# A change to a kernel

A Trainium2 kernel in raw Bass. Each change is traced through the code before it is run; then its result is given, and at the end why.

## The inputs

From the reference program:

~~~python
kernel_name = 'mk_adj_resnorm_d4_adj_r2_585aa7'
~~~

The reference program's inputs, by name, type and shape:

~~~text
x: float32 [128, 128, 128]
adj: float32 [128, 128, 128]
nodemask: float32 [128, 128]
L1_gnn_weight: float32 [5, 128, 128]
L1_gnn_w_ih: float32 [384, 128]
L1_gnn_w_hh: float32 [384, 128]
L1_gnn_b_ih: float32 [384]
L1_gnn_b_hh: float32 [384]
L2_gnn_W: float32 [128, 128]
L2_gnn_b: float32 [128]
L3_gnn_W_rel: float32 [128, 128]
L3_gnn_b_rel: float32 [128]
L3_gnn_W_root: float32 [128, 128]
L3_gnn_ln_gamma: float32 [128]
L3_gnn_ln_beta: float32 [128]
~~~

## The kernel

This version passes the check below. Parts that the changes do not touch are left out, as marked.

~~~python
from contextlib import ExitStack
import concourse.bass as bass
from concourse import mybir
F32 = mybir.dt.float32
F16 = mybir.dt.float16
I32 = mybir.dt.int32
ALU = mybir.AluOpType
ACT = mybir.ActivationFunctionType
AX = mybir.AxisListType
P = 128
C = 4
G = 4
W = C * P
BG = G * C
EPS = 1e-5
TINY_SQ = 1e-30
ATANH_MAX = 1.0 - 1e-7
BALL_MAX = 1.0 - 0.004
SERIES_BELOW = 0.25
SCALE_EXP = 8
PRE_IN, PRE_ART, PRE_XT, PRE_MM, PRE_BALL, PRE_V, PRE_LN, PRE_X1, PRE_X1T = 0, 4, 6, 7, 11, 12, 15, 16, 18
PRE_DINV = 11
POST_V2, POST_LN2, POST_X2, POST_X2T, POST_H, POST_Y = 0, 4, 5, 6, 6, 8
POST_LN3, POST_X3, POST_H3, POST_AGG, POST_CONV, POST_LN4, POST_OUT = 12, 13, 14, 15, 17, 21, 23
ART_STEPS = 20
BALL_STEPS = 2
LN_STEPS = 8
LN3_STEPS = 11
def build(nc, x, adj, nodemask, weight, w_ih, w_hh, b_ih, b_hh, w2, b2, w_rel, b_rel, w_root, gamma, beta, out):
    NB = x.shape[0] // BG
    L = weight.shape[0]
    S = L * G
    SN = S - G
    LOOP0, LOOP1 = 2, NB - 2
    with ExitStack() as ctx:
        def sb(name, shape, dt=F32):
            return ctx.enter_context(nc.sbuf_tensor(name, shape, dt))
        def pb(name, dt=F32):
            return ctx.enter_context(nc.psum_tensor(name, [P, 2048 // mybir.dt.size(dt)], dt))
        def sem(name):
            return ctx.enter_context(nc.semaphore(name))
        def sems(name, n):
            return [sem(f"{name}{i}") for i in range(n)]
        ident = sb("ident", [P, P])
        ident16 = sb("ident16", [P, P], F16)
        offdiag = sb("offdiag", [P, P])
        half16 = sb("half16", [P, 2, BG])
        w_hh_n = sb("w_hh_n", [P, 3, P])
        v_hi = sb("v_hi", [P, L, 3, P], F16)
# ... lines 50 to 74 left out
        v1 = sb("v1", [P, G, C, P])
        x1_pre = sb("x1_pre", [P, G, C, P])
        act_junk = sb("act_junk", [P, C, P], F16)
        sumsq = sb("sumsq", [P, BG])
        art = sb("art", [P, 12, BG])
        tan_scale = sb("tan_scale", [P, BG])
# ... lines 81 to 86 left out
        st1, st2, st3, st4 = (sb(f"st{i}", [P, BG, 6]) for i in range(1, 5))
        ln1, ln2, ln4 = (sb(f"ln{i}", [P, 9, BG]) for i in (1, 2, 4))
        ln3 = sb("ln3", [P, 11, BG])
        linked = sb("linked", [P, G, W], F16)
        n_first = sb("n_first", [P, G, 2, C, P], F16)
# ... lines 92 to 133 left out
        adjT_mid_in, adjT_post_in, x1_post_in = sems("adjT_mid_in", G), sems("adjT_post_in", G), sems("x1_post_in", G)
# ... lines 135 to 154 left out
        def ge(eng, s, value):
            if not isinstance(value, int) or value > 0:
                eng.wait_ge(s, value)
        def live(batch):
            return not isinstance(batch, int) or 0 <= batch < NB
        def due(b, t, first, ahead):
            for g in range(G):
                if (first + g) % S == t:
                    batch = b + ahead - (first + g) // S
                    if live(batch):
                        yield batch, g
        def due_batch(b, t, first, ahead):
            batch = b + ahead - first // S
            return [batch] if first % S == t and live(batch) else []
        def earlier(b, t, back):
            batch, slot = (b, t - back) if t >= back else (b - 1, t - back + S)
            return [(batch, slot)] if live(batch) else []
        def following(b, t):
            batch, slot = (b, t + 1) if t < S - 1 else (b + 1, 0)
            return [(batch, slot)] if live(batch) else []
        def run(eng, slot):
            for b in range(-1, LOOP0):
                for t in range(S):
                    slot(b, t)
            with eng.Fori(LOOP0, LOOP1) as b:
                for t in range(S):
                    slot(b, t)
            for b in range(LOOP1, NB + 2):
                for t in range(S):
                    slot(b, t)
        def graphs(row):
            return row[:, :].unsqueeze(1).broadcast_to([P, C, P])
        def columns(small, g):
            return small[:, C * g:C * g + C].unsqueeze(2).broadcast_to([P, C, P])
        def col(small, g, c):
            return small[:, C * g + c:C * g + c + 1]
        RSTD, SHIFT, VAR, NEG_MEAN = 6, 7, 5, 3
        def ln_dve(dve, st, ln, step, steps, batch, st_done, eps=EPS):
            me, mo, qe, qo = st[:, :, 1], st[:, :, 4], st[:, :, 2], st[:, :, 5]
            ge(dve, st_done, G * batch + G)
            dve.tensor_tensor(ln[:, 0], me, mo, ALU.add).then_inc(step, 1)
            dve.tensor_tensor(ln[:, 1], me, mo, ALU.subtract).then_inc(step, 1)
            dve.tensor_tensor(ln[:, 2], qe, qo, ALU.add).then_inc(step, 1)
            ge(dve, step, steps * batch + 2)
            dve.tensor_tensor(ln[:, 3], ln[:, 1], ln[:, 1], ALU.mult).then_inc(step, 1)
            ge(dve, step, steps * batch + 4)
            dve.scalar_tensor_tensor(out=ln[:, 4], in0=ln[:, 3], scalar=P / 4.0, in1=ln[:, 2],
                                     op0=ALU.mult, op1=ALU.add).then_inc(step, 1)
            ge(dve, step, steps * batch + 5)
            dve.tensor_scalar(ln[:, VAR], ln[:, 4], 1.0 / P, None, ALU.mult).then_inc(step, 1)
            ge(dve, step, steps * batch + 6)
            dve.tensor_scalar(ln[:, 8], ln[:, VAR], eps, None, ALU.add).then_inc(step, 1)
            dve.tensor_scalar(ln[:, NEG_MEAN], ln[:, 0], -0.5, None, ALU.mult).then_inc(step, 1)
        def ln_pool(pool, ln, step, steps, batch, g, powered, done):
            part = slice(C * g, C * g + C)
            ge(pool, step, steps * (batch + 1))
            pool.tensor_tensor(ln[:, RSTD, part], ln[:, 8, part], half16[:, 1, part], ALU.pow).then_inc(powered, 1)
            ge(pool, powered, G * batch + g + 1)
            pool.tensor_tensor(ln[:, SHIFT, part], ln[:, NEG_MEAN, part], ln[:, RSTD, part], ALU.mult).then_inc(done, 1)
        SET_MASK, SET_W2, SET_V = 4, 5, 9
        block = ctx.enter_context(nc.Block())
        @block.sync
        def _(sp):
            def load_x(at, g):
                src = x[bass.ds(at, C), :, :].rearrange("c n d -> n c d")
                sp.dma_start(x_in[:, g], src).then_inc(x_loaded[g], 16)
            def load_adj(at, g):
                src = adj[bass.ds(at, C), :, :].rearrange("c i j -> i c j")
                sp.dma_start(adj_in[:, g], src).then_inc(adj_loaded[g], 16)
# ... lines 224 to 243 left out
            def counts(*values):
                return [v if isinstance(v, int) else sp.compute_val(v) for v in values]
            def slot(b, t):
# ... lines 247 to 251 left out
                if t == 5 and live(b):
# ... lines 253 to 256 left out
                    for g in range(G):
                        x1_there, = counts(G * b + g + 1)
                        ge(sp, x1_ready, x1_there)
                        sp.dma_start(x1_post[:, g], x1_pre[:, g]).then_inc(x1_post_in[g], 16)
                if t >= S - G - 1 and t < S - 1 and live(b + 2):
                    g = t - (S - G - 1)
# ... lines 263 to 285 left out
        def _(pool):
            pool.memset(ident[:, :], 0.0).then_inc(s_const, 1)
            pool.memset(ident16[:, :], 0.0).then_inc(s_const, 1)
            pool.memset(offdiag[:, :], 1.0).then_inc(s_const, 1)
            pool.memset(half16[:, 0], 0.5).then_inc(s_const, 1)
            pool.memset(half16[:, 1], -0.5).then_inc(s_const, 1)
            pool.wait_ge(s_const, 5)
            for tile, fill in ((ident, 1.0), (ident16, 1.0), (offdiag, 0.0)):
# ... lines 294 to 296 left out
            def slot(b, t):
                for m, u in earlier(b, t, 2):
                    if u < SN:
                        ge(pool, hh_ready, SN * m + u + 1)
                        pool.tensor_tensor(hl_st[:, u % G], h_st[:, u % G], hh_st[:, u % G], ALU.subtract)\
                            .then_inc(hl_ready, 1)
                for m, u in earlier(b, t, 1):
                    h_old = h_first if u < G else h_st
                    ge(pool, cand_ready, S * m + u + 1)
                    pool.tensor_tensor(d_s[:, u % 2], h_old[:, u % G], c_s[:, u % 2], ALU.subtract).then_inc(d_ready, 1)
                for first, ahead, ln, step, steps, powered, ready in (
                        (PRE_LN, 1, ln1, ln1_step, LN_STEPS, ln1_pow, ln1_ready),
                        (POST_LN2, -1, ln2, ln2_step, LN_STEPS, ln2_pow, ln2_ready),
                        (POST_LN3, -1, ln3, ln3_step, LN3_STEPS, ln3_pow, ln3_ready),
                        (POST_LN4, -1, ln4, ln4_step, LN_STEPS, ln4_pow, ln4_ready)):
                    for m, g in due(b, t, first + 1, ahead):
                        ln_pool(pool, ln, step, steps, m, g, powered, ready)
                for q, g in due(b, t, POST_H + 1, -1):
                    ge(pool, dinv_post_done, q + 1)
                    ge(pool, h2b_done, G * q + g + 1)
                    pool.tensor_tensor(h2[:, g % 2], h2[:, g % 2], columns(dinv_post, g), ALU.mult)\
                        .then_inc(h2s_ready, 1)
                for q, g in due(b, t, POST_H3 + 1, -1):
                    ge(pool, h3g_done, G * q + g + 1)
                    pool.tensor_tensor(h3[:, g % 2], h3[:, g % 2], graphs(beta_row), ALU.add).then_inc(h3_ready, 1)
                for q, g in due(b, t, POST_LN3 + 1, -1):
                    part = slice(C * g, C * g + C)
                    pool.tensor_tensor(ln3[:, 10, part], ln3[:, 9, part], half16[:, 1, part], ALU.pow)\
                        .then_inc(ln3_factor, 1)
                for p, g in due(b, t, PRE_IN + 1, 1):
                    part = slice(C * g, C * g + C)
                    ge(pool, art_max, G * p + g + 1)
                    pool.tensor_tensor(art[:, 1, part], art[:, 0, part], half16[:, 0, part], ALU.pow).then_inc(art_norm, 1)
                for p, g in due(b, t, PRE_MM + 1, 1):
                    part = slice(C * g, C * g + C)
                    ge(pool, ball_max, G * p + g + 1)
                    pool.tensor_tensor(ball[:, 1, part], ball[:, 0, part], half16[:, 0, part], ALU.pow)\
                        .then_inc(ball_norm, 1)
                for p, g in due(b, t, PRE_DINV, 1):
                    part = slice(C * g, C * g + C)
                    ge(pool, degree_done, G * p + g + 1)
                    ge(pool, dinv_mid_done, p)
                    pool.tensor_tensor(dinv_pre[:, part], degree[:, part], half16[:, 1, part], ALU.pow)\
                        .then_inc(dinv_pre_done, 1)
                for p, g in due(b, t, PRE_X1 + 1, 1):
                    ge(pool, n_first_hi, G * p + g + 1)
                    pool.tensor_tensor(n_first[:, g, 1], x1_pre[:, g], n_first[:, g, 0], ALU.subtract)\
                        .then_inc(n_first_lo, 1)
                for p, g in due(b, t, PRE_IN, 1):
                    ge(pool, adj_loaded[g], 16 * (p + 1))
                    ge(pool, degree_done, G * p + g - 1)
                    pool.tensor_tensor(adj_off[:, g % 2], adj_in[:, g], graphs(offdiag), ALU.mult)\
                        .then_inc(adj_off_done, 1)
                for p, g in due(b, t, PRE_XT, 1):
# ... lines 351 to 360 left out
        def _(act):
            act.wait_ge(s_set_pe, 1)
            act.activation(w_ihT[:, :, :].rearrange("p k c -> p (k c)"), p_hn[:, 0:3 * P], ACT.Copy).then_inc(s_set_act, 1)
            act.wait_ge(s_set_pe, 2)
            act.activation(weightT[:, 0:W], p_r[:, :], ACT.Copy).then_inc(s_set_act, 1)
            act.wait_ge(s_set_pe, 3)
            act.activation(weightT[:, W:L * P], p_in[:, 0:L * P - W], ACT.Copy).then_inc(s_set_act, 1)
            act.wait_ge(s_set_pe, 4)
            act.activation(maskT[:, :], p_z[:, 0:P], ACT.Copy).then_inc(s_set_act, 1)
            act.wait_ge(s_set_pe, 5)
            act.activation(w2T[:, :], p_z[:, P:2 * P], ACT.Copy).then_inc(s_set_act, 1)
            for k in range(3):
                act.wait_ge(s_set_pe, 6 + k)
                act.activation(vT[:, k, 0:W], (p_hn, p_r, p_in)[k][:, :], ACT.Copy).then_inc(s_set_act, 1)
            act.wait_ge(s_set_pe, 9)
            act.activation(vT[:, :, W:L * P], p_agg[:, 0:3 * P].rearrange("p (k c) -> p k c", k=3), ACT.Copy)\
                .then_inc(s_set_act, 1)
            for l in range(L + 1):
                act.wait_ge(s_set_pe, 10 + l)
                hi = v_hi[:, l] if l < L else u_hi[:, :, :]
                act.activation(hi, (p_a, p_b)[l % 2][:, 0:3 * P].rearrange("p (k c) -> p k c", k=3), ACT.Copy)\
                    .then_inc(s_set_act, 1)
            def apply(dst, src, ln, g, done):
                for c in range(C):
                    last = act.activation(dst[:, g, c], src[:, g, c], ACT.Identity, bias=col(ln[:, SHIFT], g, c),
                                          scale=col(ln[:, RSTD], g, c))
                last.then_inc(done, 1)
            def slot(b, t):
# ... lines 389 to 392 left out
                for m, u in following(b, t):
                    ge(act, agg_ps, S * m + u + 1)
                    act.activation(agg_hi[:, u % 2], p_agg[:, :], ACT.Copy).then_inc(agg_hi_ready, 1)
                for p, g in due(b, t, PRE_X1T, 1):
                    ge(act, x1T_ps, G * p + g + 1)
                    act.activation(h_first[:, g], p_a[:, :], ACT.Copy).then_inc(h_first_ready, 1)
                    act.activation(hh_first[:, g], p_a[:, :], ACT.Copy).then_inc(hh_first_ready, 1)
                for p, g in due(b, t, PRE_MM, 1):
                    ge(act, sup_ps, G * p + g + 1)
                    act.activation(v1[:, g], p_a[:, :].rearrange("p (c d) -> p c d", c=C), ACT.Copy)\
                        .then_inc(sup_ready, 1)
                for q, g in due(b, t, POST_X2T, -1):
                    ge(act, x2T_ps, G * q + g + 1)
                    ge(act, h2_ps, G * q + g - 1)
                    act.activation(x2T[:, g % 2], p_b[:, :], ACT.Copy).then_inc(x2T_ready, 1)
                if live(b):
                    ge(act, gates_ps, 4 * (S * b + t) + 4)
                    ge(act, zd_done, S * b + t - 1)
                    act.activation(z_s[:, t % 2], p_z[:, :], ACT.Sigmoid, bias=bias_rz[:, 1:2], scale=down[:, 1:2])\
                        .then_inc(z_ready, 1)
                    ge(act, t2_done, S * b + t + 1)
                    ge(act, h_done, S * b + t - 1)
                    act.activation(c_s[:, t % 2], t_s[:, t % 2], ACT.Tanh, bias=bi[:, 2:3], scale=down[:, 2:3])\
                        .then_inc(cand_ready, 1)
                for p, g in due(b, t, PRE_IN, 1):
                    ge(act, adjT_ps, G * p + g + 1)
                    ge(act, adjT_mid_in[g], 16 * p)
                    act.activation(adjT_pre[:, g].rearrange("p c i -> p (c i)"), p_a[:, :], ACT.Copy)\
                        .then_inc(adjT_ready, 1)
                for q, g in due(b, t, POST_AGG, -1):
                    ge(act, h3T_ps, G * q + g + 1)
                    ge(act, conv_ps, G * q + g - 1)
                    act.activation(h3T[:, g % 2], p_a[:, :], ACT.Copy).then_inc(h3T_ready, 1)
                    ge(act, agg3_ps, G * q + g + 1)
                    act.activation(agg3[:, g % 2], p_b[:, :], ACT.Copy).then_inc(agg3_ready, 1)
                for p, g in due(b, t, PRE_X1, 1):
                    ge(act, ln1_ready, G * p + g + 1)
                    ge(act, x1_post_in[g], 16 * p)
                    apply(x1_pre, v1, ln1, g, x1_ready)
                    ge(act, x1_ready, G * p + g + 1)
                    act.activation(n_first[:, g, 0], x1_pre[:, g], ACT.Copy).then_inc(n_first_hi, 1)
                for m, u in earlier(b, t, 1):
                    if u < SN:
                        ge(act, h_done, S * m + u + 1)
                        act.activation(hh_st[:, u % G], h_st[:, u % G], ACT.Copy).then_inc(hh_ready, 1)
                for q, g in due(b, t, POST_X2, -1):
                    ge(act, ln2_ready, G * q + g + 1)
                    apply(res, res, ln2, g, x2_ready)
                for q, g in due(b, t, POST_X3, -1):
                    ge(act, ln3_ready, G * q + g + 1)
                    apply(res, res, ln3, g, x3_ready)
                for p in due_batch(b, t, PRE_ART + 1, 1):
                    ge(act, art_step, ART_STEPS * p + 5)
                    act.activation(art[:, 8], art[:, 7], ACT.Ln).then_inc(art_ln_done, 1)
                for p in due_batch(b, t, PRE_BALL, 1):
                    ge(act, ball_norm, G * (p + 1))
                    act.activation(ball[:, 2], ball[:, 1], ACT.Tanh).then_inc(ball_tanh, 1)
                for p, g in due(b, t, PRE_IN, 1):
                    ge(act, x_loaded[g], 16 * (p + 1))
                    ge(act, sumsq_done, G * p + g)
                    for c in range(C):
                        last = act.activation(act_junk[:, c], x_in[:, g, c], ACT.Square, accum_out=col(sumsq, g, c))
                    last.then_inc(sumsq_done, 1)
                for p, g in due(b, t, PRE_MM, 1):
                    ge(act, sup_ready, G * p + g + 1)
                    ge(act, sup_sq_done, G * p + g)
                    for c in range(C):
                        last = act.activation(act_junk[:, c], v1[:, g, c], ACT.Square, accum_out=col(sup_sq, g, c))
                    last.then_inc(sup_sq_done, 1)
            run(act, slot)
        @block.vector
        def _(dve):
# ... lines 465 to 475 left out
            down_i, up_i = down[:, :].bitcast(I32), up[:, :].bitcast(I32)
            dve.tensor_scalar(down_i, up_i, 0x7F800000, None, ALU.bitwise_and).then_inc(s_set_dve, 1)
            dve.wait_ge(s_set_dve, 5)
            dve.tensor_scalar(up_i, down_i, -1.0, float((254 + SCALE_EXP) << 23), ALU.mult, ALU.add).then_inc(s_set_dve, 1)
            dve.wait_ge(s_set_dve, 6)
            dve.tensor_scalar(down_i, up_i, -1.0, float(254 << 23), ALU.mult, ALU.add).then_inc(s_set_dve, 1)
            for k in range(3):
                dve.tensor_scalar(vT[:, k], vT[:, k], up[:, k:k + 1], None, ALU.mult).then_inc(s_set_dve, 1)
                dve.tensor_scalar(w_hh_n[:, k], w_hh_n[:, k], up[:, k:k + 1], None, ALU.mult).then_inc(s_set_dve, 1)
            dve.wait_ge(s_w[3], 16)
            dve.wait_ge(s_w[4], 16)
            dve.tensor_tensor(bias_rz[:, :], bi[:, :], bh[:, :], ALU.add).then_inc(s_set_dve, 1)
            dve.tensor_tensor(bias_hn[:, :], bh[:, 2:3], up[:, 2:3], ALU.mult).then_inc(s_set_dve, 1)
            for k, tile in ((8, w_rel_s), (9, w_root_s), (10, b_rel_row)):
                dve.wait_ge(s_w[k], 16)
                dve.tensor_scalar(tile[:, :], tile[:, :], 0.5, None, ALU.mult).then_inc(s_half, 1)
            for l in range(L + 1):
                dve.wait_ge(s_set_act, 10 + l)
# ... lines 494 to 496 left out
            def bn(src, g, st, done, src_done, value):
                ge(dve, src_done, value)
                for c in range(C):
                    last = dve.bn_stats(st[:, C * g + c], src[:, g, c])
                last.then_inc(done, 1)
            def art_steps(p):
                k0 = ART_STEPS * p
                def ts(dst, src, wait, a, c_, oa, ob=ALU.bypass):
                    ge(dve, art_step, k0 + wait)
                    dve.tensor_scalar(dst, src, a, c_, oa, ob).then_inc(art_step, 1)
                def tt(dst, i0, i1, wait, op):
                    ge(dve, art_step, k0 + wait)
                    dve.tensor_tensor(dst, i0, i1, op).then_inc(art_step, 1)
                return k0, ts, tt
            def slot(b, t):
                n = S * b + t
                if live(b):
                    ge(dve, r_ready, n + 1)
                    dve.scalar_tensor_tensor(out=t_s[:, t % 2], in0=p_hn[:, :], scalar=bias_hn[:, 0:1],
                                             in1=r_s[:, t % 2], op0=ALU.add, op1=ALU.mult).then_inc(t_done, 1)
                for m, u in following(b, t):
                    ge(dve, agg_hi_ready, S * m + u + 1)
                    dve.tensor_tensor(agg_lo[:, u % 2], p_agg[:, :], agg_hi[:, u % 2], ALU.subtract)\
                        .then_inc(agg_lo_ready, 1)
                if live(b):
                    ge(dve, gates_ps, 4 * n + 3)
                    ge(dve, t_done, n + 1)
                    dve.tensor_tensor(t_s[:, t % 2], p_in[:, :], t_s[:, t % 2], ALU.add).then_inc(t2_done, 1)
                for p, g in due(b, t, PRE_IN + 1, 1):
                    part = slice(C * g, C * g + C)
                    ge(dve, sumsq_done, G * p + g + 1)
                    dve.tensor_scalar(art[:, 0, part], sumsq[:, part], TINY_SQ, None, ALU.max).then_inc(art_max, 1)
                for p, g in due(b, t, PRE_MM + 1, 1):
                    part = slice(C * g, C * g + C)
                    ge(dve, sup_sq_done, G * p + g + 1)
                    dve.tensor_scalar(ball[:, 0, part], sup_sq[:, part], TINY_SQ, None, ALU.max).then_inc(ball_max, 1)
                for q, g in due(b, t, POST_CONV, -1):
                    ge(dve, conv_ps, G * q + g + 1)
                    ge(dve, out_stored[g], 16 * q)
                    dve.tensor_tensor(v4[:, g], p_b[:, :].rearrange("p (c d) -> p c d", c=C), graphs(b_rel_row),
                                      ALU.add).then_inc(conv_done, 1)
                for m, u in earlier(b, t, 1):
                    ge(dve, z_ready, S * m + u + 1)
                    ge(dve, d_ready, S * m + u + 1)
                    dve.tensor_tensor(d_s[:, u % 2], z_s[:, u % 2], d_s[:, u % 2], ALU.mult).then_inc(zd_done, 1)
                    ge(dve, zd_done, S * m + u + 1)
                    if u < G:
                        ge(dve, hT_ps, G * (m - 1) + u + 1)
                    dve.tensor_tensor(h_st[:, u % G], c_s[:, u % 2], d_s[:, u % 2], ALU.add).then_inc(h_done, 1)
                if live(b) and 2 <= t < SN + 2:
                    u = t - 2
                    ge(dve, nt_ps, SN * b + u + 1)
                    dve.tensor_copy(n_st[:, u % G].rearrange("p s c d -> p (s c d)"), p_nt[:, :]).then_inc(n_ready, 1)
                for q, g in due(b, t, POST_CONV, -1):
                    ge(dve, conv_done, G * q + g + 1)
                    dve.scalar_tensor_tensor(out=v4[:, g], in0=v4[:, g], scalar=0.0, in1=res[:, g],
                                             op0=ALU.max, op1=ALU.add).then_inc(v4_done, 1)
                    bn(v4, g, st4, st4_done, v4_done, G * q + g + 1)
                for q, g in due(b, t, POST_H, -1):
                    ge(dve, h2_ps, G * q + g + 1)
                    ge(dve, y_ps, G * q + g - 1)
                    dve.tensor_tensor(h2[:, g % 2], p_b[:, :].rearrange("p (c d) -> p c d", c=C), graphs(b2_row), ALU.add)\
                        .then_inc(h2b_done, 1)
                for p in due_batch(b, t, PRE_ART + 1, 1):
                    k0, ts, tt = art_steps(p)
                    ge(dve, art_norm, G * (p + 1))
                    ts(art[:, 2], art[:, 1], 0, ATANH_MAX, None, ALU.min)
                    ts(art[:, 3], art[:, 2], 1, 1.0, None, ALU.add)
                    ts(art[:, 4], art[:, 2], 2, -1.0, 1.0, ALU.mult, ALU.add)
                    ge(dve, art_step, k0 + 3)
                    dve.reciprocal(art[:, 5], art[:, 4]).then_inc(art_step, 1)
                    tt(art[:, 7], art[:, 3], art[:, 5], 4, ALU.mult)
                    ge(dve, art_step, k0 + 5)
                    dve.reciprocal(art[:, 6], art[:, 1]).then_inc(art_step, 1)
                    tt(art[:, 3], art[:, 2], art[:, 2], 6, ALU.mult)
                    ts(art[:, 4], art[:, 3], 7, 1.0 / 15, None, ALU.mult)
                    for i, k in enumerate((13, 11, 9, 7, 5, 3)):
                        ge(dve, art_step, k0 + 8 + i)
                        dve.scalar_tensor_tensor(out=art[:, 4], in0=art[:, 4], scalar=1.0 / k, in1=art[:, 3],
                                                 op0=ALU.add, op1=ALU.mult).then_inc(art_step, 1)
                    ts(art[:, 5], art[:, 4], 14, 1.0, None, ALU.add)
                    ts(art[:, 10], art[:, 2], 15, SERIES_BELOW, None, ALU.is_lt)
                for p in due_batch(b, t, PRE_ART + 2, 1):
                    k0, ts, tt = art_steps(p)
                    ge(dve, art_ln_done, p + 1)
                    ge(dve, art_step, k0 + 16)
                    dve.scalar_tensor_tensor(out=art[:, 9], in0=art[:, 8], scalar=0.5, in1=art[:, 6],
                                             op0=ALU.mult, op1=ALU.mult).then_inc(art_step, 1)
                    tt(art[:, 11], art[:, 5], art[:, 9], 17, ALU.subtract)
                    tt(art[:, 11], art[:, 11], art[:, 10], 18, ALU.mult)
                    tt(tan_scale[:, :], art[:, 11], art[:, 9], 19, ALU.add)
                for p in due_batch(b, t, PRE_BALL + 1, 1):
                    k0 = BALL_STEPS * p
                    ge(dve, ball_norm, G * (p + 1))
                    dve.reciprocal(ball[:, 3], ball[:, 1]).then_inc(ball_step, 1)
                    ge(dve, ball_tanh, p + 1)
                    ge(dve, ball_step, k0 + 1)
                    dve.scalar_tensor_tensor(out=ball[:, 3], in0=ball[:, 2], scalar=BALL_MAX, in1=ball[:, 3],
                                             op0=ALU.min, op1=ALU.mult).then_inc(ball_step, 1)
                for p, g in due(b, t, PRE_V, 1):
                    ge(dve, ball_step, BALL_STEPS * (p + 1))
                    for c in range(C):
                        last = dve.scalar_tensor_tensor(out=v1[:, g, c], in0=v1[:, g, c], scalar=col(ball[:, 3], g, c),
                                                        in1=x_in[:, g, c], op0=ALU.mult, op1=ALU.add)
                    last.then_inc(v1_done, 1)
                    bn(v1, g, st1, st1_done, v1_done, G * p + g + 1)
                for q, g in due(b, t, POST_H3, -1):
                    ge(dve, x3_ready, G * q + g + 1)
                    ge(dve, ln3_factor, G * q + g + 1)
                    ge(dve, agg3_ps, G * q + g - 1)
                    for c in range(C):
                        last = dve.scalar_tensor_tensor(out=h3[:, g % 2, c], in0=res[:, g, c], scalar=col(ln3[:, 10], g, c),
                                                        in1=gamma_row[:, :], op0=ALU.mult, op1=ALU.mult)
                    last.then_inc(h3g_done, 1)
                for q, g in due(b, t, POST_OUT, -1):
                    ge(dve, ln4_ready, G * q + g + 1)
                    for c in range(C):
                        last = dve.tensor_scalar(v4[:, g, c], v4[:, g, c], col(ln4[:, RSTD], g, c),
                                                 col(ln4[:, SHIFT], g, c), ALU.mult, ALU.add)
                    last.then_inc(out_ready, 1)
                if t == PRE_ART - 1:
                    if live(b - 1):
                        ge(dve, dinv_mid_done, b)
                        ge(dve, v3_done, G * (b - 1))
                        dve.tensor_copy(dinv_post[:, :], dinv_mid[:, :])\
                            .then_inc(dinv_post_done, 1)
                    if live(b):
                        ge(dve, dinv_pre_done, G * (b + 1))
                        ge(dve, dinv_post_done, b)
                        dve.tensor_copy(dinv_mid[:, :], dinv_pre[:, :])\
                            .then_inc(dinv_mid_done, 1)
                for q in due_batch(b, t, POST_LN2, -1):
                    ln_dve(dve, st2, ln2, ln2_step, LN_STEPS, q, st2_done)
                for q in due_batch(b, t, POST_LN4, -1):
                    ln_dve(dve, st4, ln4, ln4_step, LN_STEPS, q, st4_done, EPS / 4)
                for p in due_batch(b, t, PRE_LN, 1):
                    ln_dve(dve, st1, ln1, ln1_step, LN_STEPS, p, st1_done)
                for q in due_batch(b, t, POST_LN3, -1):
                    ln_dve(dve, st3, ln3, ln3_step, LN3_STEPS, q, st3_done)
                    k0 = LN3_STEPS * q
                    ge(dve, ln3_step, k0 + 7)
                    dve.reciprocal(ln3[:, 9], ln3[:, 8]).then_inc(ln3_step, 1)
                    ge(dve, ln3_step, k0 + 9)
                    dve.tensor_tensor(ln3[:, 9], ln3[:, 9], ln3[:, VAR], ALU.mult).then_inc(ln3_step, 1)
                    ge(dve, ln3_step, k0 + 10)
                    dve.tensor_scalar(ln3[:, 9], ln3[:, 9], EPS, None, ALU.add).then_inc(ln3_step, 1)
                for p, g in due(b, t, PRE_IN, 1):
                    if g == 0:
                        ge(dve, dinv_pre_done, G * p)
                    ge(dve, adj_off_done, G * p + g + 1)
                    dve.tensor_reduce(degree[:, C * g:C * g + C], adj_off[:, g % 2], AX.X, ALU.add)\
                        .then_inc(degree_done, 1)
                if t >= S - G and live(b + 1):
                    g = t - (S - G)
                    ge(dve, agg_ps, S * b + t + 1)
                    ge(dve, adj_loaded[g], 16 * (b + 2))
                    dve.tensor_scalar(linked[:, g], adj_in[:, g].rearrange("p c j -> p (c j)"), 0.0, None,
                                      ALU.not_equal).then_inc(linked_ready, 1)
                for q, g in due(b, t, POST_Y, -1):
                    ge(dve, y_ps, G * q + g + 1)
                    for c in range(C):
                        last = dve.scalar_tensor_tensor(out=res[:, g, c], in0=p_a[:, P * c:P * c + P],
                                                        scalar=col(dinv_post, g, c), in1=res[:, g, c],
                                                        op0=ALU.mult, op1=ALU.add)
                    last.then_inc(v3_done, 1)
                    bn(res, g, st3, st3_done, v3_done, G * q + g + 1)
                for q, g in due(b, t, POST_V2, -1):
                    ge(dve, hT_ps, G * q + g + 1)
                    ge(dve, mask_in, 16 * (q + 1))
                    ge(dve, x1_post_in[g], 16 * (q + 1))
                    for c in range(C):
                        last = dve.scalar_tensor_tensor(out=res[:, g, c], in0=p_b[:, P * c:P * c + P],
# ... lines 669 to 674 left out
        def _(pe):
            def turn(dst, src, n, identity=ident):
                for k in range(n):
                    last = pe.transpose(dst[:, P * k:P * k + P], src(k), identity[:, :])
                return last
# ... lines 680 to 709 left out
            def claim(b, bank):
                if reader[bank]:
                    s, per, off, c = reader[bank]
                    ge(pe, s, per * (b + off) + c)
            def read_by(b, bank, s, batch_off, g):
                reader[bank] = (s, G, batch_off, g + 1)
            def next_iteration():
                for k, v in reader.items():
                    if v:
                        reader[k] = (v[0], v[1], v[2] - 1, v[3])
            def split3(bank, hi, lo, xh, xl, start, stop, before_lo=None):
                pe.matmul(bank[:, :], hi, xh, start=start, stop=False)
                pe.matmul(bank[:, :], lo, xh, start=False, stop=False)
                if before_lo:
                    before_lo()
                return pe.matmul(bank[:, :], hi, xl, start=False, stop=stop)
            def off_of(first, g, ahead):
                return ahead - (first + g) // S
            def aggregate(b, t):
# ... lines 729 to 741 left out
            def slot(b, t):
# ... lines 743 to 766 left out
                for p, g in due(b, t, PRE_X1T, 1):
                    ge(pe, x1_ready, G * p + g + 1)
                    claim(b, "a")
                    turn(p_a, lambda c: x1_pre[:, g, c], C).then_inc(x1T_ps, 1)
                    read_by(b, "a", hh_first_ready, off_of(PRE_X1T, g, 1), g)
                for q, g in due(b, t, POST_CONV, -1):
# ... lines 773 to 841 left out
_INS = ['x', 'adj', 'nodemask', 'L1_gnn_weight', 'L1_gnn_w_ih', 'L1_gnn_w_hh', 'L1_gnn_b_ih', 'L1_gnn_b_hh',
        'L2_gnn_W', 'L2_gnn_b', 'L3_gnn_W_rel', 'L3_gnn_b_rel', 'L3_gnn_W_root', 'L3_gnn_ln_gamma', 'L3_gnn_ln_beta']
_OUTS = [((128, 128, 128), 'float32')]
def kernel(**inputs):
# ... lines 846 to 851 left out
    for name in _INS:
        a = _np.ascontiguousarray(inputs[name])
        arrays[f"in_{name}_dram"] = a
        args.append(nc.dram_tensor(f"in_{name}_dram", a.shape, _mybir.dt.from_np(a.dtype), kind="ExternalInput").ap())
    for i, (shape, dtype) in enumerate(_OUTS):
        dt = _mybir.dt.from_np(_np.dtype(dtype))
        args.append(nc.dram_tensor(f"out_{i}_dram", shape, dt, kind="ExternalOutput").ap())
# ... lines 859 to 863 left out
~~~

## The check

Each version is built for the chip and then run in the instruction-level simulator with its race detector on. The run must end, and the outputs must be finite and agree with the reference within bounds. A version can fail by a data race, a semaphore race, a deadlock, NaN or inf, wrong values, a read of memory that it has not written, or a refusal by the build. The simulator fills memory that was never written with NaN and refuses most reads of bytes that still belong to an earlier tile. The race detector takes semaphore waits and drains, with what follows from them, as order. Queue order serves between TensorE's matmuls and transposes, except in the row-tile case below; on another engine it does not order a compute instruction's write after an earlier compute instruction's read, whatever the distance. It also counts as data races, when nothing orders them, two engines on one PSUM bank and 32-partition quadrant, reads included; two matmuls from different row tiles of one tiling mode into one bank and quadrant; and two Pool instructions in which different Q7 cores both read or both write the same 16 partitions, the cores being counted from each operand's start partition. A wait on an engine's compute instruction covers its earlier compute instructions. Most reads of SBUF or PSUM bytes last written under another tensor's name are refused, padding included.

## Change 1, to the kernel above

~~~diff
--- before.py
+++ after.py
@@ -17,14 +17,15 @@
 ATANH_MAX = 1.0 - 1e-7
 BALL_MAX = 1.0 - 0.004
 SERIES_BELOW = 0.25
+SERIES = (11, 9, 7, 5, 3)
 SCALE_EXP = 8
 PRE_IN, PRE_ART, PRE_XT, PRE_MM, PRE_BALL, PRE_V, PRE_LN, PRE_X1, PRE_X1T = 0, 4, 6, 7, 11, 12, 15, 16, 18
 PRE_DINV = 11
 POST_V2, POST_LN2, POST_X2, POST_X2T, POST_H, POST_Y = 0, 4, 5, 6, 6, 8
 POST_LN3, POST_X3, POST_H3, POST_AGG, POST_CONV, POST_LN4, POST_OUT = 12, 13, 14, 15, 17, 21, 23
-ART_STEPS = 20
+ART_STEPS = 18
 BALL_STEPS = 2
-LN_STEPS = 8
+LN_STEPS = 7
 LN3_STEPS = 11
 def build(nc, x, adj, nodemask, weight, w_ih, w_hh, b_ih, b_hh, w2, b2, w_rel, b_rel, w_root, gamma, beta, out):
     NB = x.shape[0] // BG
@@ -188,27 +189,26 @@
             return small[:, C * g:C * g + C].unsqueeze(2).broadcast_to([P, C, P])
         def col(small, g, c):
             return small[:, C * g + c:C * g + c + 1]
-        RSTD, SHIFT, VAR, NEG_MEAN = 6, 7, 5, 3
+        NEG_MEAN, VAR, RSTD, SHIFT, VAR_EPS = 1, 5, 6, 7, 8
         def ln_dve(dve, st, ln, step, steps, batch, st_done, eps=EPS):
             me, mo, qe, qo = st[:, :, 1], st[:, :, 4], st[:, :, 2], st[:, :, 5]
             ge(dve, st_done, G * batch + G)
+            dve.tensor_tensor(ln[:, 1], me, mo, ALU.subtract).then_inc(step, 1)
             dve.tensor_tensor(ln[:, 0], me, mo, ALU.add).then_inc(step, 1)
-            dve.tensor_tensor(ln[:, 1], me, mo, ALU.subtract).then_inc(step, 1)
             dve.tensor_tensor(ln[:, 2], qe, qo, ALU.add).then_inc(step, 1)
+            ge(dve, step, steps * batch + 1)
+            dve.tensor_tensor(ln[:, 3], ln[:, 1], ln[:, 1], ALU.mult).then_inc(step, 1)
             ge(dve, step, steps * batch + 2)
-            dve.tensor_tensor(ln[:, 3], ln[:, 1], ln[:, 1], ALU.mult).then_inc(step, 1)
+            dve.tensor_scalar(ln[:, NEG_MEAN], ln[:, 0], -0.5, None, ALU.mult).then_inc(step, 1)
             ge(dve, step, steps * batch + 4)
             dve.scalar_tensor_tensor(out=ln[:, 4], in0=ln[:, 3], scalar=P / 4.0, in1=ln[:, 2],
                                      op0=ALU.mult, op1=ALU.add).then_inc(step, 1)
-            ge(dve, step, steps * batch + 5)
-            dve.tensor_scalar(ln[:, VAR], ln[:, 4], 1.0 / P, None, ALU.mult).then_inc(step, 1)
             ge(dve, step, steps * batch + 6)
-            dve.tensor_scalar(ln[:, 8], ln[:, VAR], eps, None, ALU.add).then_inc(step, 1)
-            dve.tensor_scalar(ln[:, NEG_MEAN], ln[:, 0], -0.5, None, ALU.mult).then_inc(step, 1)
+            dve.tensor_scalar(ln[:, VAR_EPS], ln[:, 4], 1.0 / P, eps, ALU.mult, ALU.add).then_inc(step, 1)
         def ln_pool(pool, ln, step, steps, batch, g, powered, done):
             part = slice(C * g, C * g + C)
             ge(pool, step, steps * (batch + 1))
-            pool.tensor_tensor(ln[:, RSTD, part], ln[:, 8, part], half16[:, 1, part], ALU.pow).then_inc(powered, 1)
+            pool.tensor_tensor(ln[:, RSTD, part], ln[:, VAR_EPS, part], half16[:, 1, part], ALU.pow).then_inc(powered, 1)
             ge(pool, powered, G * batch + g + 1)
             pool.tensor_tensor(ln[:, SHIFT, part], ln[:, NEG_MEAN, part], ln[:, RSTD, part], ALU.mult).then_inc(done, 1)
         SET_MASK, SET_W2, SET_V = 4, 5, 9
@@ -304,13 +304,6 @@
                     h_old = h_first if u < G else h_st
                     ge(pool, cand_ready, S * m + u + 1)
                     pool.tensor_tensor(d_s[:, u % 2], h_old[:, u % G], c_s[:, u % 2], ALU.subtract).then_inc(d_ready, 1)
-                for first, ahead, ln, step, steps, powered, ready in (
-                        (PRE_LN, 1, ln1, ln1_step, LN_STEPS, ln1_pow, ln1_ready),
-                        (POST_LN2, -1, ln2, ln2_step, LN_STEPS, ln2_pow, ln2_ready),
-                        (POST_LN3, -1, ln3, ln3_step, LN3_STEPS, ln3_pow, ln3_ready),
-                        (POST_LN4, -1, ln4, ln4_step, LN_STEPS, ln4_pow, ln4_ready)):
-                    for m, g in due(b, t, first + 1, ahead):
-                        ln_pool(pool, ln, step, steps, m, g, powered, ready)
                 for q, g in due(b, t, POST_H + 1, -1):
                     ge(pool, dinv_post_done, q + 1)
                     ge(pool, h2b_done, G * q + g + 1)
@@ -319,6 +312,13 @@
                 for q, g in due(b, t, POST_H3 + 1, -1):
                     ge(pool, h3g_done, G * q + g + 1)
                     pool.tensor_tensor(h3[:, g % 2], h3[:, g % 2], graphs(beta_row), ALU.add).then_inc(h3_ready, 1)
+                for first, ahead, ln, step, steps, powered, ready in (
+                        (PRE_LN, 1, ln1, ln1_step, LN_STEPS, ln1_pow, ln1_ready),
+                        (POST_LN2, -1, ln2, ln2_step, LN_STEPS, ln2_pow, ln2_ready),
+                        (POST_LN3, -1, ln3, ln3_step, LN3_STEPS, ln3_pow, ln3_ready),
+                        (POST_LN4, -1, ln4, ln4_step, LN_STEPS, ln4_pow, ln4_ready)):
+                    for m, g in due(b, t, first + 1, ahead):
+                        ln_pool(pool, ln, step, steps, m, g, powered, ready)
                 for q, g in due(b, t, POST_LN3 + 1, -1):
                     part = slice(C * g, C * g + C)
                     pool.tensor_tensor(ln3[:, 10, part], ln3[:, 9, part], half16[:, 1, part], ALU.pow)\
@@ -414,6 +414,12 @@
                     ge(act, h_done, S * b + t - 1)
                     act.activation(c_s[:, t % 2], t_s[:, t % 2], ACT.Tanh, bias=bi[:, 2:3], scale=down[:, 2:3])\
                         .then_inc(cand_ready, 1)
+                for p, g in due(b, t, PRE_X1, 1):
+                    ge(act, ln1_ready, G * p + g + 1)
+                    ge(act, x1_post_in[g], 16 * p)
+                    apply(x1_pre, v1, ln1, g, x1_ready)
+                    ge(act, x1_ready, G * p + g + 1)
+                    act.activation(n_first[:, g, 0], x1_pre[:, g], ACT.Copy).then_inc(n_first_hi, 1)
                 for p, g in due(b, t, PRE_IN, 1):
                     ge(act, adjT_ps, G * p + g + 1)
                     ge(act, adjT_mid_in[g], 16 * p)
@@ -425,12 +431,6 @@
                     act.activation(h3T[:, g % 2], p_a[:, :], ACT.Copy).then_inc(h3T_ready, 1)
                     ge(act, agg3_ps, G * q + g + 1)
                     act.activation(agg3[:, g % 2], p_b[:, :], ACT.Copy).then_inc(agg3_ready, 1)
-                for p, g in due(b, t, PRE_X1, 1):
-                    ge(act, ln1_ready, G * p + g + 1)
-                    ge(act, x1_post_in[g], 16 * p)
-                    apply(x1_pre, v1, ln1, g, x1_ready)
-                    ge(act, x1_ready, G * p + g + 1)
-                    act.activation(n_first[:, g, 0], x1_pre[:, g], ACT.Copy).then_inc(n_first_hi, 1)
                 for m, u in earlier(b, t, 1):
                     if u < SN:
                         ge(act, h_done, S * m + u + 1)
@@ -442,8 +442,8 @@
                     ge(act, ln3_ready, G * q + g + 1)
                     apply(res, res, ln3, g, x3_ready)
                 for p in due_batch(b, t, PRE_ART + 1, 1):
-                    ge(act, art_step, ART_STEPS * p + 5)
-                    act.activation(art[:, 8], art[:, 7], ACT.Ln).then_inc(art_ln_done, 1)
+                    ge(act, art_step, ART_STEPS * p + 7)
+                    act.activation(art[:, 11], art[:, 7], ACT.Ln).then_inc(art_ln_done, 1)
                 for p in due_batch(b, t, PRE_BALL, 1):
                     ge(act, ball_norm, G * (p + 1))
                     act.activation(ball[:, 2], ball[:, 1], ACT.Tanh).then_inc(ball_tanh, 1)
@@ -535,6 +535,22 @@
                     ge(dve, out_stored[g], 16 * q)
                     dve.tensor_tensor(v4[:, g], p_b[:, :].rearrange("p (c d) -> p c d", c=C), graphs(b_rel_row),
                                       ALU.add).then_inc(conv_done, 1)
+                for q in due_batch(b, t, POST_LN2, -1):
+                    ln_dve(dve, st2, ln2, ln2_step, LN_STEPS, q, st2_done)
+                for q in due_batch(b, t, POST_LN4, -1):
+                    ln_dve(dve, st4, ln4, ln4_step, LN_STEPS, q, st4_done, EPS / 4)
+                for p in due_batch(b, t, PRE_LN, 1):
+                    ln_dve(dve, st1, ln1, ln1_step, LN_STEPS, p, st1_done)
+                for q in due_batch(b, t, POST_LN3, -1):
+                    ln_dve(dve, st3, ln3, ln3_step, LN3_STEPS, q, st3_done)
+                    k0 = LN3_STEPS * q
+                    dve.tensor_scalar(ln3[:, VAR], ln3[:, 4], 1.0 / P, None, ALU.mult).then_inc(ln3_step, 1)
+                    ge(dve, ln3_step, k0 + 7)
+                    dve.reciprocal(ln3[:, 9], ln3[:, VAR_EPS]).then_inc(ln3_step, 1)
+                    ge(dve, ln3_step, k0 + 9)
+                    dve.tensor_tensor(ln3[:, 9], ln3[:, 9], ln3[:, VAR], ALU.mult).then_inc(ln3_step, 1)
+                    ge(dve, ln3_step, k0 + 10)
+                    dve.tensor_scalar(ln3[:, 9], ln3[:, 9], EPS, None, ALU.add).then_inc(ln3_step, 1)
                 for m, u in earlier(b, t, 1):
                     ge(dve, z_ready, S * m + u + 1)
                     ge(dve, d_ready, S * m + u + 1)
@@ -561,30 +577,29 @@
                     k0, ts, tt = art_steps(p)
                     ge(dve, art_norm, G * (p + 1))
                     ts(art[:, 2], art[:, 1], 0, ATANH_MAX, None, ALU.min)
+                    dve.reciprocal(art[:, 6], art[:, 1]).then_inc(art_step, 1)
+                    ts(art[:, 4], art[:, 2], 1, -1.0, 1.0, ALU.mult, ALU.add)
                     ts(art[:, 3], art[:, 2], 1, 1.0, None, ALU.add)
-                    ts(art[:, 4], art[:, 2], 2, -1.0, 1.0, ALU.mult, ALU.add)
                     ge(dve, art_step, k0 + 3)
                     dve.reciprocal(art[:, 5], art[:, 4]).then_inc(art_step, 1)
-                    tt(art[:, 7], art[:, 3], art[:, 5], 4, ALU.mult)
-                    ge(dve, art_step, k0 + 5)
-                    dve.reciprocal(art[:, 6], art[:, 1]).then_inc(art_step, 1)
-                    tt(art[:, 3], art[:, 2], art[:, 2], 6, ALU.mult)
-                    ts(art[:, 4], art[:, 3], 7, 1.0 / 15, None, ALU.mult)
-                    for i, k in enumerate((13, 11, 9, 7, 5, 3)):
-                        ge(dve, art_step, k0 + 8 + i)
-                        dve.scalar_tensor_tensor(out=art[:, 4], in0=art[:, 4], scalar=1.0 / k, in1=art[:, 3],
+                    tt(art[:, 8], art[:, 2], art[:, 2], 1, ALU.mult)
+                    tt(art[:, 7], art[:, 3], art[:, 5], 5, ALU.mult)
+                    ts(art[:, 9], art[:, 8], 6, 1.0 / SERIES[0], None, ALU.mult)
+                    ts(art[:, 10], art[:, 2], 1, SERIES_BELOW, None, ALU.is_lt)
+                    for i, k in enumerate(SERIES[1:]):
+                        ge(dve, art_step, k0 + (9 + i if i else 8))
+                        dve.scalar_tensor_tensor(out=art[:, 9], in0=art[:, 9], scalar=1.0 / k, in1=art[:, 8],
                                                  op0=ALU.add, op1=ALU.mult).then_inc(art_step, 1)
-                    ts(art[:, 5], art[:, 4], 14, 1.0, None, ALU.add)
-                    ts(art[:, 10], art[:, 2], 15, SERIES_BELOW, None, ALU.is_lt)
+                    ts(art[:, 9], art[:, 9], 13, 1.0, None, ALU.add)
                 for p in due_batch(b, t, PRE_ART + 2, 1):
                     k0, ts, tt = art_steps(p)
                     ge(dve, art_ln_done, p + 1)
-                    ge(dve, art_step, k0 + 16)
-                    dve.scalar_tensor_tensor(out=art[:, 9], in0=art[:, 8], scalar=0.5, in1=art[:, 6],
+                    ge(dve, art_step, k0 + 14)
+                    dve.scalar_tensor_tensor(out=art[:, 5], in0=art[:, 11], scalar=0.5, in1=art[:, 6],
                                              op0=ALU.mult, op1=ALU.mult).then_inc(art_step, 1)
-                    tt(art[:, 11], art[:, 5], art[:, 9], 17, ALU.subtract)
-                    tt(art[:, 11], art[:, 11], art[:, 10], 18, ALU.mult)
-                    tt(tan_scale[:, :], art[:, 11], art[:, 9], 19, ALU.add)
+                    tt(art[:, 9], art[:, 9], art[:, 5], 15, ALU.subtract)
+                    tt(art[:, 9], art[:, 9], art[:, 10], 16, ALU.mult)
+                    tt(tan_scale[:, :], art[:, 9], art[:, 5], 17, ALU.add)
                 for p in due_batch(b, t, PRE_BALL + 1, 1):
                     k0 = BALL_STEPS * p
                     ge(dve, ball_norm, G * (p + 1))
@@ -625,21 +640,6 @@
                         ge(dve, dinv_post_done, b)
                         dve.tensor_copy(dinv_mid[:, :], dinv_pre[:, :])\
                             .then_inc(dinv_mid_done, 1)
-                for q in due_batch(b, t, POST_LN2, -1):
-                    ln_dve(dve, st2, ln2, ln2_step, LN_STEPS, q, st2_done)
-                for q in due_batch(b, t, POST_LN4, -1):
-                    ln_dve(dve, st4, ln4, ln4_step, LN_STEPS, q, st4_done, EPS / 4)
-                for p in due_batch(b, t, PRE_LN, 1):
-                    ln_dve(dve, st1, ln1, ln1_step, LN_STEPS, p, st1_done)
-                for q in due_batch(b, t, POST_LN3, -1):
-                    ln_dve(dve, st3, ln3, ln3_step, LN3_STEPS, q, st3_done)
-                    k0 = LN3_STEPS * q
-                    ge(dve, ln3_step, k0 + 7)
-                    dve.reciprocal(ln3[:, 9], ln3[:, 8]).then_inc(ln3_step, 1)
-                    ge(dve, ln3_step, k0 + 9)
-                    dve.tensor_tensor(ln3[:, 9], ln3[:, 9], ln3[:, VAR], ALU.mult).then_inc(ln3_step, 1)
-                    ge(dve, ln3_step, k0 + 10)
-                    dve.tensor_scalar(ln3[:, 9], ln3[:, 9], EPS, None, ALU.add).then_inc(ln3_step, 1)
                 for p, g in due(b, t, PRE_IN, 1):
                     if g == 0:
                         ge(dve, dinv_pre_done, G * p)
~~~

### Trace

**1. Hunks in order.**
- Constants: adds `SERIES`; `ART_STEPS` goes 20→18 and `LN_STEPS` 8→7; `LN3_STEPS` stays 11.
- `ln_dve`/`ln_pool`: `NEG_MEAN` moves from column 3 to column 1 of `ln`; instructions are reordered; the scale and eps steps are fused into `VAR_EPS` (column 8); the waits on `step` change.
- Pool `slot`: the `ln_pool` loop moves after the `h2` and `h3` blocks (`ln*_step`, `*_pow`, `*_ready`).
- Activation `slot`: the `PRE_X1` block moves ahead of the `PRE_IN` and `POST_AGG` copies (`x1_pre`, `n_first`).
- Activation `Ln`: waits for 7 rather than 5 and writes `art[:, 11]` rather than `art[:, 8]`.
- Vector `slot`: the four `ln_dve` blocks move from after `POST_OUT` and the dinv copies to just after the first `POST_CONV` block (`st1`..`st4`, `ln1`..`ln4`).
- Vector art blocks: new column use, new order, shorter series.

**2. Size of S.** The copy `vT[:, :, W:L * P]` takes `p_agg[:, 0:3 * P]` with `k=3`, so L*128 - 512 = 128 and L = 5. Then S = 20 and SN = 16. `due` fires for group g at t = (first+g) % 20 and `due_batch` at t = first % 20.

**3. Step counts in `ln_dve`.** The order is: 1 `ln[:,1]`, 2 `ln[:,0]`, 3 `ln[:,2]`, 4 `ln[:,3]`, 5 `NEG_MEAN`, 6 `ln[:,4]`, 7 `VAR_EPS`. That makes seven, equal to `LN_STEPS`. Instruction 4 waits for 1, instruction 6 for 4 (columns 3 and 2), instruction 7 for 6. For LN3, 8 is `VAR` (reads column 4, covered by the wait for 6), 9 is the reciprocal (wait 7), 10 the product (wait 9), 11 the add (wait 10). That is 11, as `LN3_STEPS` says. Every read of a fresh value is covered.

**4. Does the new `NEG_MEAN` column overwrite something still being read?** Instruction 4 reads `ln[:, 1]` twice. Instruction 5 is `dve.tensor_scalar(ln[:, NEG_MEAN], ln[:, 0], -0.5, ...)` and writes column 1 after `ge(dve, step, steps * batch + 2)`. A value of 2 covers instructions 1 and 2 only, so the read by instruction 4 is not covered. The check does not count Vector queue order as ordering a write after an earlier read. This is an unordered write after read, if execution reaches it.

**5. Art chain.** The order is: 1 `art2`, 2 `art6`, 3 `art4`, 4 `art3`, 5 `art5`, 6 `art8`, 7 `art7`, 8 `art9`, 9 `art10`, 10–13 four series steps, 14 `+1`, and in the next slot 15–18. That is 18, equal to `ART_STEPS`.
- The reciprocal at 5 waits for 3, which covers `art4`; 7 waits for 5, covering `art3` and `art5`; 8 waits for 6.
- The series waits are 8, 10, 11, 12, each naming the previous write of `art9`. Step 14 waits for 13.
- `art5` is rewritten at 15 after a wait for 14, past its reader at 7. Steps 16–18 wait for 15, 16, 17.
- The next batch's first write waits for 18p, past all readers.
The chain closes on its own numbers.

**6. `Ln` into column 11.** Activation waits for `ART_STEPS * p + 7`, so `art7` exists. The previous reader of column 11 is step 15 of batch p-1, below 18p+7. Vector waits for `art_ln_done` p+1 before reading it. Column 11 has no other writer in the new code.

**7. Series accuracy.** Five coefficients after the 1 leave a first omitted term of x^12/13. At x = 0.25 that is about 4.6e-9 relative, below fp32 resolution. Above 0.25 the `is_lt` mask selects the logarithm.

**8. Moved `ln_dve` blocks: are their statistics issued earlier in the Vector queue?** Each begins with `ge(dve, st_done, G * batch + G)`, and `bn` on this same engine makes those increments.
- LN2 runs at t = 4. The line writing `st2` is left out, but `POST_V2` occupies t = 0..3, earlier slots.
- LN3 runs at t = 12; `bn(res, g, st3, ...)` belongs to `POST_Y`, t = 8..11, earlier slots.
- LN4 runs at 21 % 20 = 1; `POST_CONV` covers 17, 18, 19 and 20 % 20 = 0. The g = 3 share comes at t = 0 of that same b, one slot before.
- LN1 runs at t = 15; `PRE_V` covers 12, 13, 14 and 15. Group 3 falls in the same slot, so the order within the slot decides.

**9. Slot t = 15 by hand.** Take b = -1, the first pass of `run`. `due_batch(-1, 15, PRE_LN, 1)` gives p = -1 + 1 - 15 // 20 = 0, which is live. The call emits `ge(dve, st1_done, 4)` first. By then `bn(v1, g, st1, st1_done, ...)` has been issued for g = 0 (t = 12), g = 1 (t = 13) and g = 2 (t = 14), so `st1_done` can reach 3. The fourth increment comes from `for p, g in due(b, t, PRE_V, 1)` with (12 + 3) % 20 = 15, printed further down the same `slot`, after the art, ball and other blocks.

Vector's instruction stream therefore holds the wait for 4 ahead of the instruction that makes the fourth increment. In the earlier version the LN1 block stood below `PRE_V`, so group 3's `bn` preceded the wait.

**10. Can anything else release it?** `st1_done` is the `done` argument of the `st1` call to `bn` alone among the printed lines, with one increment per group on the last `bn_stats`. The Trainium skill's overview says each engine has its own instruction stream and program counter, and its PSUM page calls the Vector queue strict FIFO, so the later `bn` cannot pass the wait. The wait stays at 3 of 4. Pool at t = 16 then waits for `ln1_step` to reach 7, and Activation's `PRE_X1` waits for `ln1_ready`, both for ever.

**11. Other moved blocks, and what precedes the stall.** On Pool, `ln_pool` at `PRE_LN + 1` = 16 now follows the h2 and h3 blocks, which concern earlier batches. On Activation, `PRE_X1` at t = 16..19 passes `POST_AGG` at 15..18; it waits for `ln1_ready`, made at t = 16..19, and does not write a PSUM bank.

Does the race of step 4 come first? At b = -1, the `POST_LN2`, `POST_LN3` and `POST_LN4` calls have ahead = -1, so their batch is negative and `live` drops them. The first `ln_dve` to be emitted is LN1 at t = 15. It stops at its opening `ge`, before instructions 4 and 5. The race is never executed.

The art chain at t = 5 and 6 runs before the stall and was found ordered.

**12. Weighing.** Two faults are present: the write of `ln[:, 1]` that nothing orders behind its reader, and the wait for group 3's statistics placed ahead of the instruction that makes them. The second holds on every schedule, comes in the first pass at t = 15, and blocks the engine before the first can occur. The omitted lines of other engines cannot advance Vector past its own wait. The forecast is a deadlock, with Vector stuck on `st1_done` >= 4.

Verdict before the run: it deadlocks (chance of passing: 2 in 100).

### Result

The version deadlocked.

~~~text
DeadlockException: Deadlock detected!
simulate(): machine quiescent with 41 timeline(s) still parked — deadlock:
  core 0 I-1848: parked on SemWait { wait: SyncWait { sync_type: semaphore, id: 222, ant_name: Some("ln1_ready"), wait_mode: sem_ge_imm, wait_value: Some(1), wait_reg: None }, receive_overhead_ns: 8 }
  core 0 I-4222: parked on SemWait { wait: SyncWait { sync_type: semaphore, id: 160, ant_name: Some("st1_done"), wait_mode: sem_ge_imm, wait_value: Some(4), wait_reg: None }, receive_overhead_ns: 7 }
[cut]
~~~

## Trying a fix

Steps 9 and 10 found this: I-4222 is Vector at `st1_done` >= 4, and I-1848 is Activation at `ln1_ready` >= 1; the list is cut. LN1 must follow `PRE_V`. Step 4's masked race is mended too: `NEG_MEAN` must wait for count 4.

~~~diff
--- before.py
+++ after.py
@@ -199,7 +199,6 @@
             ge(dve, step, steps * batch + 1)
             dve.tensor_tensor(ln[:, 3], ln[:, 1], ln[:, 1], ALU.mult).then_inc(step, 1)
-            ge(dve, step, steps * batch + 2)
+            ge(dve, step, steps * batch + 4)
             dve.tensor_scalar(ln[:, NEG_MEAN], ln[:, 0], -0.5, None, ALU.mult).then_inc(step, 1)
-            ge(dve, step, steps * batch + 4)
             dve.scalar_tensor_tensor(out=ln[:, 4], in0=ln[:, 3], scalar=P / 4.0, in1=ln[:, 2],
                                      op0=ALU.mult, op1=ALU.add).then_inc(step, 1)
@@ -540,6 +539,4 @@
                 for q in due_batch(b, t, POST_LN4, -1):
                     ln_dve(dve, st4, ln4, ln4_step, LN_STEPS, q, st4_done, EPS / 4)
-                for p in due_batch(b, t, PRE_LN, 1):
-                    ln_dve(dve, st1, ln1, ln1_step, LN_STEPS, p, st1_done)
                 for q in due_batch(b, t, POST_LN3, -1):
                     ln_dve(dve, st3, ln3, ln3_step, LN3_STEPS, q, st3_done)
@@ -616,4 +613,6 @@
                     last.then_inc(v1_done, 1)
                     bn(v1, g, st1, st1_done, v1_done, G * p + g + 1)
+                for p in due_batch(b, t, PRE_LN, 1):
+                    ln_dve(dve, st1, ln1, ln1_step, LN_STEPS, p, st1_done)
                 for q, g in due(b, t, POST_H3, -1):
                     ge(dve, x3_ready, G * q + g + 1)
~~~

Group 3's `bn` now precedes the wait for `st1_done` in slot 15, and the wait for 4 covers the square that reads `ln[:, 1]` before `NEG_MEAN` replaces it. The step counts stay 7 and 11. The other three blocks take statistics from earlier slots. What remains is a fault hidden by the early stall, in the reordered Pool or Activation waits against left-out TensorE lines; the printed dependencies show none, so passing is likely. Chance of passing: 86 in 100.

The patched version passed the check.

The pass confirms that `bn` ahead of the LN1 block and the wait for 4 together suffice in the simulator (not run on a chip). It proves neither mend alone. The patch cures the fault and gives up LN1's earlier place and `NEG_MEAN`'s issue after count 2. By the printed lines, LN1's starting place below the dinv copies would end the deadlock too; that was not run with the rest of the change. The forecast's "earlier slots" rests, for `st2`, on a left-out line.

## Why change 1 failed

The deciding rule comes from a skill page: the Vector queue is strict FIFO, so a later instruction cannot pass a wait. The starting kernel kept LN1 below `PRE_V`.

The second fault's rule is the check's: Vector queue order does not order a write after an earlier read. In the starting kernel `NEG_MEAN` was column 3, written after a wait for 6, past its reader.

A chip would be harmed by the deadlock too, since nothing else printed increments `st1_done` (not run on a chip).

The trace in hindsight. The forecast of the trace was right. Step 9 decided it by placing group 3's `bn` and LN1 both in t = 15, and step 10 closed it. The failing run settles that LN1's opening wait is met first, so it never reached the race of step 4. In the patched version LN1 runs and `NEG_MEAN` waits for 4, which covers instruction 4's read of column 1; no run shows that race by itself. Step 8 rested on a left-out line for the writer of `st2`, which does not matter to the deadlock.

To carry over. On an in-order engine, each increment that a wait needs and that the same engine makes must stand ahead of the wait in its stream. When a block that holds a wait moves up, find the slot of the last such increment; if it is the same slot, the order within the slot decides.
